# A change to a kernel

A Trainium2 kernel in raw Bass. Each change is traced through the code before it is run; then its result is given, and at the end why.

## The inputs

From the reference program:

~~~python
kernel_name = 'mk_adj_preln_d1_adj_r2_5f6166'
_drawn_inputs = setup_inputs
def setup_inputs(seed: int=0):
    np.random.seed(seed)
    _w = jnp.asarray
    def _rec_inputs():
        import jax
        import jax.numpy as jnp
        _gk = jax.random.key(seed)
        x = 7.22e-05 + 1 * jax.random.normal(jax.random.fold_in(_gk, 1), (64, 128, 1024), jnp.float32)
        _a = jax.random.bernoulli(jax.random.fold_in(_gk, 2), 0.03125, (128, 128))
        _a = jnp.logical_or(_a, jnp.swapaxes(_a, -1, -2))
        _a = jnp.logical_or(_a, jnp.eye(128, dtype=bool))
        _af = _a.astype(jnp.float32)
        _af = _af * jax.random.uniform(jax.random.fold_in(_gk, 3), (128, 128), jnp.float32, 0.05, 0.27663)
        adj = _af
        return (x, adj)
    x, adj = _rec_inputs()
    def _L0_gnn_setup():
        import jax, jax.numpy as jnp
        import numpy as np
        N, B, T = (1024, 16, 128)
        key = jax.random.key(seed)
        k1, k2, k3, k4 = jax.random.split(key, 4)
        x = jax.random.normal(k1, (B, T, N), dtype=jnp.float32)
        weight = jax.random.normal(k2, (T, T), dtype=jnp.float32) * (1.0 / np.sqrt(T))
        bias = jax.random.normal(k3, (T,), dtype=jnp.float32) * 0.01
        u = jax.random.uniform(k4, (N * N, 2), dtype=jnp.float32, minval=1e-06, maxval=1.0 - 1e-06)
        gumbel = -jnp.log(-jnp.log(u))
        return {'x': x, 'weight': weight, 'bias': bias, 'gumbel': gumbel}
    _L0_gnn_all = _L0_gnn_setup()
    _L0_gnn_in = {k: v for k, v in _L0_gnn_all.items() if k in ('bias', 'gumbel')}
    del _L0_gnn_all
    return {'x': x, 'adj': adj, 'L0_gnn_bias': _L0_gnn_in['bias'], 'L0_gnn_gumbel': _L0_gnn_in['gumbel']}
def setup_inputs(seed=0):
    import zlib
    import numpy as np
    out = dict(_drawn_inputs(seed))
    spreads = {}
    factors = {'L0_gnn_bias': 6.683, 'L0_gnn_gumbel': 5.902}
    for name, (base, spread) in spreads.items():
        noise = np.random.default_rng([zlib.crc32(name.encode()), seed]).standard_normal(out[name].shape)
        drawn = base * np.exp(spread * noise) if base else spread * noise
        out[name] = jnp.asarray(drawn.astype(out[name].dtype))
    for name, factor in factors.items():
        out[name] = (out[name] * factor).astype(out[name].dtype)
    return out
~~~

## The kernel

This version passes the check below. Parts that the changes do not touch are left out, as marked.

~~~python
from contextlib import ExitStack
import concourse.bass as bass
from concourse import mybir
ALU = mybir.AluOpType
ACT = mybir.ActivationFunctionType
AX_X = mybir.AxisListType.X
F32 = mybir.dt.float32
F16 = mybir.dt.float16
P = 128
BODY1 = 16
KEPT = (0, 8)
KEEP_AFTER = (4, 11)
NORM_GROUPS = tuple((j, 2) for j in range(0, BODY1, 2))
LAST_GROUPS = NORM_GROUPS[:-1] + ((BODY1 - 2, 1), (BODY1 - 1, 1))
POOLED = (1, 3, 6)
BODY = 8
RESIDENT = 0
GUMBEL_SLOTS = 7
POOL_MARGINS = 6
EPS = 1e-5
NORM_MIN = 1e-12
TINY = 1e-30
COMMON_SCALE = 0.125
W_SCALE = 1024.0
Y_SCALE = 256.0
A_SCALE = 2.0 ** 14
Q_MIN = 1e-6
def gnn_kernel(nc, x, adj, bias, gumbel, out):
    B, T, N = x.shape
    C = N // P
    H = 512
    TRIPS1, TRIPS = B // BODY1, B // BODY
    NG, HS = len(NORM_GROUPS), 8
    PAIRS = BODY // 2
    HC = C // 2
    NK, QC = len(KEPT), 2
# ... lines 37 to 39 left out
    with ExitStack() as ctx:
        def sb(name, shape, dt=F32):
            return ctx.enter_context(nc.sbuf_tensor(name, shape, dt))
        def sem(name):
            return ctx.enter_context(nc.semaphore(name))
        xring = sb("xring", [P, BODY, N])
        hring = sb("hring", [P, 5, N])
        ybuf = sb("ybuf", [P, 7, N])
        zbuf = sb("zbuf", [P, 4, N])
        obuf = sb("obuf", [P, 4, N])
# ... lines 50 to 58 left out
        w_unit = sb("w_unit", [P, P])
# ... lines 60 to 94 left out
        sq = zbuf[:, 2, :]
        x1 = ([xring[:, k, :] for k in range(8)] + [ybuf[:, k, :] for k in range(7)] + [obuf[:, 0, :]])
        gum7 = a16[:, :, :, :, :].bitcast(F32).rearrange("p k m c n -> p (k m c n)").rearrange(
            "p (r n) -> p r n", r=GUMBEL_SLOTS)
        gum = [gum7[:, k, :] for k in range(GUMBEL_SLOTS)] + [
            obuf[:, 2:4, :].rearrange("p a n -> p (a n)")]
        g0, g1 = ([g.rearrange("p (d g) -> p g d", g=2)[:, k, :] for g in gum] for k in (0, 1))
        margin = g0
        h1 = [hring[:, k, :] for k in range(4)] + [zbuf[:, k, :] for k in (1, 2, 3)] + [obuf[:, 1, :]]
        def tile16(half, mat, k):
            return a16[:, half, mat, 2 * k:2 * k + 2, :].rearrange("p c n -> p (c n)")
        sim_flat = xring[:, 4:8, :].rearrange("p a n -> p (a n)")
        sim_start = [sum(C - 1 - m for m in range(k)) * P for k in range(C)]
        def sim_copy(k, c):
            a = sim_start[k] + (c - k - 1) * P
            return sim_flat[:, a:a + P]
        masked = [tile16(half, mat, k) for half, mat in ((0, 5), (1, 5), (1, 3), (1, 4)) for k in (0, 1)]
        count16 = [tile16(c // 4, 1 + c // 2 % 2, c % 2) for c in range(C)]
        squares = a16[:, 0, 0, :, :].bitcast(F32).rearrange("p c n -> p (c n)")
        first_h = {4: hring[:, 0, :], 5: hring[:, 1, :]}
        rows_hi, rows_lo = xring[:, 4:8, :], xring[:, 0:4, :]
        spare = hring[:, 3:5, :].rearrange("p a (b n) -> p (a b) n", b=2)
        side = hring[:, 3, 0:H]
        x_first = {j: obuf[:, j % 4, :] for j in range(2, BODY)}
        z = zbuf[:, :, :].rearrange("p a (b n) -> p (a b) n", b=2)
        y16 = ybuf[:, :, :].bitcast(F16).rearrange("p a n -> p (a n)").rearrange(
            "p (q k u n) -> p q k u n", q=2, k=2, u=7)
        h32 = hring[:, 2, :]
        h16 = [hring[:, k, :].bitcast(F16).rearrange("p (k n) -> p k n", k=2) for k in (0, 1)]
        o = [[obuf[:, 2 * q + b, :] for b in (0, 1)] for q in (0, 1)]
        LO, HI = slice(0, H), slice(H, N)
        ps = ctx.enter_context(nc.psum_tensor("ps", [P, 8, H], F32))
        pair = [ps[:, 2 * k:2 * k + 2, :].rearrange("p a n -> p (a n)") for k in range(4)]
        ps_avg = pair[0]
        ps_xw1 = pair[1]
        ps_w = ps[:, 7, :]
        ps_back = [ps[:, g % 2, g // 2 * QC * P:(g // 2 + 1) * QC * P] for g in range(C // QC)]
        ps_sim = [pair[k] for k in (2, 0, 1, 3)] * 2
        ps_sym = [pair[k] for k in (2, 0, 1, 3)]
        ps_com = [pair[2], pair[0]]
        ps_diag = pair[1]
        ps_top = [ps[:, 6, :], ps[:, 0, :]]
        ps_q = pair[2]
        ps_a, ps_b, ps_d = ([ps[:, 3 * q + k, :] for q in (0, 1)] for k in range(3))
        ps_xw2 = pair[3]
        FIRST_OUT = ((0, LO, ps_a[0]), (1, LO, ps_b[0]), (0, HI, ps_d[0]), (1, HI, ps_a[1]))
        s_consts = sem("consts_loaded")
        s_bias = sem("bias_loaded")
        s_x1 = [sem(f"x1_loaded{j}") for j in range(BODY1)]
        s_gum = [sem(f"gumbel_loaded{k}") for k in range(C)]
        s_x2 = [sem(f"x2_loaded{j}") for j in range(BODY)]
        s_store = [sem(f"stored{k}") for k in range(4)]
        s_ident = sem("ident_built")
# ... lines 148 to 192 left out
        s_cnt = sem("top_count_read")
        s_k0 = sem("k0_ready")
        s_kap = sem("kappa_chain")
        s_wout = sem("w_out_ready")
        s_e = sem("root_ready")
        s_a32 = sem("a32_ready")
        s_t = sem("t_ready")
        s_ahi = sem("a_high_ready")
        s_alo = sem("a_low_ready")
        s_xf = {j: sem(f"x_first_loaded{j}") for j in range(2, BODY)}
        s_first = sem("first_pair_block_read")
        s_fh = sem("first_h_ready")
        s_spill = sem("xw_of_batch_4_stored")
        s_h32 = sem("h32_ready")
        s_hhi = sem("h_high_ready")
        s_hlo = sem("h_low_ready")
        s_xw2 = sem("xw2_ready")
        s_z = sem("z_ready")
        s_zs = sem("z_sums_ready")
        s_yhi = sem("y_high_ready")
        s_y = sem("y_ready")
        s_mm = sem("product_ready")
        s_v = sem("partial_sum_read")
        s_c = sem("block_read")
        s_out = sem("out_ready")
        s_xbias = sem("last_x_with_bias")
        s_end = sem("last_half_ready")
        block = ctx.enter_context(nc.Block())
        def before(i, j):
            return sum(k not in EARLY for k in range(1, j)) if isinstance(i, int) and i == 0 else (
                (BODY - 1) * i + j - 1 - len(EARLY))
        ALL_NORMS = NG * TRIPS1 + len(LAST_GROUPS)
        parts = [p5[:, 24 * k:24 * k + 24].rearrange("p (b k) -> p b k", b=2) for k in range(len(POOLED))]
# ... lines 226 to 232 left out
        def pooled(i, g):
            return g == POOLED[0] or g in POOLED and not (isinstance(i, int) and i == TRIPS1 - 1)
        def plain(i, q):
            if isinstance(i, int) and i == TRIPS1 - 1:
                return plain3[{0: 0, 2: 1, 3: 0, 4: 2, 5: 1, 6: 0}[q]]
            rank = [k for k in range(NG) if k not in POOLED].index(q)
            return plain3[2 if rank == NG - len(POOLED) - 1 else rank % 2]
        def moments_before(g, i):
            return sum(n for k, (_, n) in enumerate(groups_of(i)[:g]) if not pooled(i, k))
        def chain_before(g, i):
            return sum(13 if pooled(i, k) else 3 for k in range(g))
        MOMENTS, CHAIN = BODY1 - 2 * len(POOLED), 3 * NG + 10 * len(POOLED)
        def groups_of(i):
            return LAST_GROUPS if isinstance(i, int) and i == TRIPS1 - 1 else NORM_GROUPS
        def norm_group(j, i=0):
            return [a + n > j for a, n in groups_of(i)].index(True)
        GROUPS = ((0, 2), (2, 1), (3, 2), (5, 2))
        A12 = 6
        EARLY = (1, 4, 5)
        FIRST, SECOND = (0, A12, 1, 2), (3, 4, 5, 6)
        @block.sync
        def _(sp):
            for q in s_store:
                sp.sem_inc(q, 16)
            sp.dma_start(w[:], adj).then_inc(s_consts, 16)
            sp.dma_start(x1[0], x[0]).then_inc(s_x1[0], 16)
            sp.dma_start(x1[1], x[1]).then_inc(s_x1[1], 16)
            sp.dma_start(bias_sb[:], bias_col).then_inc(s_bias, 16)
            for j in range(2, BODY1):
                sp.dma_start(x1[j], x[j]).then_inc(s_x1[j], 16)
            def load1(i, j):
                sp.wait_ge(s_h, BODY1 * (i - 1) + j + 1)
                sp.dma_start(x1[j], x[BODY1 * i + j]).then_inc(s_x1[j], 16)
            def load_gumbel(c):
                sp.dma_start(gum[c], gumbel_rows[c]).then_inc(s_gum[c], 16)
            with sp.Fori(1, TRIPS1 - 1) as i:
                for j in range(BODY1):
                    load1(i, j)
            for j in range(BODY1):
                load1(TRIPS1 - 1, j)
            for c in range(C):
                load_gumbel(c)
            sp.wait_ge(s_adj, C)
            for j in range(2, BODY):
                if j > 5:
                    sp.wait_ge(s_hhi, j - 5)
                sp.dma_start(x_first[j], x[j]).then_inc(s_xf[j], 16)
            sp.wait_ge(s_t, 4)
            for j in (0, 1, 2, 3):
                sp.dma_start(xring[:, j, :], x[j]).then_inc(s_x2[j], 16)
            sp.wait_ge(s_alo, 11)
            for j in (4, 5, 6, 7):
                sp.dma_start(xring[:, j, :], x[j]).then_inc(s_x2[j], 16)
            def store_and_reload(i, j, more):
                sp.wait_ge(s_out, BODY * i + j + 1)
                sp.dma_start(out[BODY * i + j], o[j // 2 % 2][j % 2]).then_inc(s_store[j % 4], 16)
                if more:
                    sp.dma_start(xring[:, j, :], x[BODY * (i + 1) + j]).then_inc(s_x2[j], 16)
            with sp.Fori(0, TRIPS - 1) as i:
                for j in range(BODY):
                    store_and_reload(i, j, True)
            for j in range(BODY - 2):
                store_and_reload(TRIPS - 1, j, False)
            sp.wait_ge(s_end, 1)
            sp.dma_start(out[B - 1][:, HI], o[1][1][:, HI]).then_inc(s_store[3], 16)
            store_and_reload(TRIPS - 1, BODY - 2, False)
            sp.wait_ge(s_end, 2)
            sp.dma_start(out[B - 1][:, LO], o[1][1][:, LO]).then_inc(s_store[3], 16)
            for k, q in enumerate(s_store):
                sp.wait_ge(q, 16 * (B // 4 + (2 if k == 3 else 1)))
        @block.gpsimd
        def _(pool):
# ... lines 305 to 389 left out
            def z_sums(r):
                pool.wait_ge(s_z, 2 * r + 2)
                pool.wait_ge(s_y, 4 * r + 4)
                nc.gpsimd.tensor_tensor(z[:, 4, :], z[:, 0, :], z[:, 3, :], ALU.add).then_inc(s_zs, 1)
                pool.wait_ge(s_zs, 4 * r + 1)
                nc.gpsimd.tensor_tensor(z[:, 5, :], z[:, 4, :], z[:, 1, :], ALU.subtract).then_inc(s_zs, 1)
                nc.gpsimd.tensor_tensor(z[:, 6, :], z[:, 1, :], z[:, 0, :], ALU.subtract).then_inc(s_zs, 1)
                pool.wait_ge(s_zs, 4 * r + 2)
                nc.gpsimd.tensor_tensor(z[:, 7, :], z[:, 2, :], z[:, 5, :], ALU.subtract).then_inc(s_zs, 1)
            def roots(n, a, b):
                pool.wait_ge(s_degmin, 2 * n + 2)
                nc.gpsimd.tensor_tensor(q_raw[:, a:b], degree_min[:, a:b], neg_quarter[:, a:b],
                                        ALU.pow).then_inc(s_qraw, 1)
# ... lines 403 to 411 left out
        def _(act):
            def relu1(i, j):
                act.wait_ge(s_norm, NG * (i + 1) + norm_group(j, i) + 1)
                last = (j + BODY1 - HS) % BODY1
                trip = i + 1 if j >= HS else i
                act.wait_ge(s_hpe, BODY1 * trip + last + 1)
                t = BODY1 * i + j
                nc.scalar.activation(h1[j % HS], x1[j], ACT.Relu, bias=nbias[:, bass.ds(t, 1)],
                                     scale=rstd[:, bass.ds(t, 1)]).then_inc(s_h, 1)
            def keep(n):
                act.wait_ge(s_xw1, n + 1)
                nc.scalar.activation(xw_res[:, bass.ds(n, 1), :].rearrange("p a n -> p (a n)"),
                                     ps_xw1, ACT.Copy).then_inc(s_xw1used, 1)
            act.wait_ge(s_wchain, 5)
            nc.scalar.activation(w_unit[:], w_inv[:], ACT.Copy).then_inc(s_w, 1)
            act.sem_inc(s_xw1used, 1)
            act.sem_inc(s_v, 3)
            def relus(i):
                for j in range(BODY1):
                    relu1(i, j)
                    if j in KEEP_AFTER and not (isinstance(i, int) and j == KEEP_AFTER[1]):
                        keep(NK * i + KEEP_AFTER.index(j))
# ... lines 434 to 436 left out
            def relu2_wide(i, q, b):
                i, q = i + q // PAIRS, q % PAIRS
                j = 2 * q + b
                n = (BODY - 1) * i + j - 1
                first = isinstance(i, int) and i == 0 and j in x_first
                src = x_first[j] if first else xring[:, j, :]
                if first:
                    act.wait_ge(s_xf[j], 16)
                else:
                    act.wait_ge(s_x2[j], 16 * (i + 1))
                act.wait_ge(s_hlo, before(i, j) + 1)
                back = (3 if q == 1 else 2) if b == 0 else (1 if q == 0 else 2)
                act.wait_ge(s_xw2, n + 3 - back)
                t = BODY * i + j
                nc.scalar.activation(h32, src, ACT.Relu, bias=nbias[:, bass.ds(t, 1)],
                                     scale=rstd[:, bass.ds(t, 1)]).then_inc(s_h32, 1)
            def relu2_high(i, q, b):
                i, q = i + q // PAIRS, q % PAIRS
                j = 2 * q + b
                first = isinstance(i, int) and i == 0 and j in x_first
                src = x_first[j] if first else xring[:, j, :]
                t = BODY * i + j
                nc.scalar.activation(h16[b][:, 0, :], src, ACT.Relu, bias=nbias[:, bass.ds(t, 1)],
                                     scale=rstd[:, bass.ds(t, 1)]).then_inc(s_hhi, 1)
            def relu2(i, q, b):
                if 2 * (q % PAIRS) + b != RESIDENT:
                    relu2_wide(i, q, b)
                    relu2_high(i, q, b)
            def z_of(i, q, b):
                i, q = i + q // PAIRS, q % PAIRS
                j, r = 2 * q + b, PAIRS * i + q
                if b == 0:
                    act.wait_ge(s_y, 4 * r + 4)
                if isinstance(i, int) and i == 0 and j == EARLY[1]:
                    src = xw_res[:, 0:1, :].rearrange("p a (m n) -> p (a m) n", m=2)
                elif j == RESIDENT:
                    src = xw_res[:, bass.ds(i, 1), :].rearrange("p a (m n) -> p (a m) n", m=2)
                else:
                    act.wait_ge(s_xw2, (BODY - 1) * i + j + 2)
                    src = ps_xw2.rearrange("p (m n) -> p m n", m=2)
                dst = z[:, 1:3, :] if b == 0 else z[:, 0:4:3, :]
                nc.scalar.activation(dst, src, ACT.Copy, scale=Y_SCALE / W_SCALE).then_inc(s_z, 1)
            def y_high_first(u):
                act.wait_ge(s_z, 2)
                nc.scalar.activation(y16[:, 0, 0, u, :], z[:, (u + 1) % 4, :], ACT.Copy).then_inc(s_yhi, 1)
            def y_high(i, q, g):
                i, q = i + q // PAIRS, q % PAIRS
                r = PAIRS * i + q
                if g == 0:
                    act.wait_ge(s_z, 2 * r + 1)
                    act.wait_ge(s_mm, 7 * (r + 1))
                elif g == 1:
                    act.wait_ge(s_z, 2 * r + 2)
                else:
                    act.wait_ge(s_zs, 4 * r + 2 * g - 2)
                a, n = GROUPS[g]
                nc.scalar.activation(y16[:, q % 2, 0, a:a + n, :], z[:, a + 1:a + 1 + n, :],
                                     ACT.Copy).then_inc(s_yhi, 1)
            def partial(i, q, k):
                r = PAIRS * i + q
                later = isinstance(r, int) and r == 2
                if k == 0 and later:
                    act.wait_ge(s_alo, 12)
                elif k == (2 if later else 0):
                    act.wait_ge(s_store[2 * (q % 2)], 16 * ((PAIRS // 2) * i + q // 2 + 1))
                    act.wait_ge(s_store[2 * (q % 2) + 1], 16 * ((PAIRS // 2) * i + q // 2 + 1))
                if k == 1:
                    act.wait_ge(s_c, 4 * r + 6)
                made = (1, 3, 4) if isinstance(r, int) and r == 1 else (1, 2, 3)
                act.wait_ge(s_mm, 14 + 7 * r + made[k])
                dst = (side if later else o[q % 2][0][:, 0:H], p5[:], o[q % 2][0][:, H:N])[k]
                src = (ps_b, ps_d, ps_b)[k][q % 2]
                nc.scalar.activation(dst, src, ACT.Identity, bias=bias_sb[:, 0:1],
                                     scale=w_out[:, 0:1]).then_inc(s_v, 1)
            def act_pair(i, q, ahead1, ahead2):
# ... lines 512 to 524 left out
                if ahead1:
                    y_high(i, q + 1, 2)
                    y_high(i, q + 1, 3)
            def copied(c):
                act.wait_ge(s_com, c + 1)
                nc.scalar.activation(count16[c][:, (c + 1) * P:], ps_com[c % 2][:, (c + 1) * P:],
                                     ACT.Copy).then_inc(s_copy, 1)
            def relu_first(j):
                act.wait_ge(s_xf[j], 16)
                act.wait_ge(s_xw2, j)
                nc.scalar.activation(first_h[j], x_first[j], ACT.Relu, bias=nbias[:, j:j + 1],
                                     scale=rstd[:, j:j + 1]).then_inc(s_fh, 1)
            for g in range(C // QC):
                if g == 0:
                    act.wait_ge(s_havg, TRIPS1)
                elif g == HC // QC:
                    act.wait_ge(s_hpe, BODY1 * (TRIPS1 + 1))
                m = slice(g * QC * P, (g + 1) * QC * P)
# ... lines 543 to 549 left out
            for c in range(C - 1):
# ... lines 551 to 553 left out
                                     ACT.Copy).then_inc(s_simcopy, 1)
                if c == 1:
                    z_of(0, 0, 0)
                elif 2 <= c <= 5:
                    y_high_first(c - 2)
            for c in range(0, C, 2):
                act.wait_ge(s_sym, c + 1)
                nc.scalar.activation(nmask[:, c, :], ps_sym[c % 4], ACT.Sign,
                                     accum_out=row_count[:, c:c + 1]).then_inc(s_mask[0], 1)
            relu2(0, 1, 0)
            copied(0)
            relu2(0, 1, 1)
            copied(1)
            z_of(0, 1, 0)
            y_high(0, 1, 0)
            copied(2)
            z_of(0, 1, 1)
            y_high(0, 1, 1)
            copied(3)
            relu_first(4)
            copied(4)
            y_high(0, 1, 2)
            copied(5)
            y_high(0, 1, 3)
            copied(6)
            relu_first(5)
            act.wait_ge(s_xw2, 6)
            nc.scalar.activation(xw_res[:, 0, :], ps_xw2, ACT.Copy).then_inc(s_spill, 1)
            def square(rows, k, half, c):
                if k == 0 and half == 0 and c == 0:
                    act.wait_ge(s_kap, 3)
                act.wait_ge(s_e, C * k + HC * half + c + 1)
                r = rows[:, c, half * H:(half + 1) * H]
                nc.scalar.activation(r, r, ACT.Square, scale=kappa[:, 0:1]).then_inc(s_a32, 1)
            def high(mat, src):
                nc.scalar.activation(a16[:, 0, mat, :, :], src, ACT.Copy).then_inc(s_ahi, 1)
            def first_out(n):
                b, m, bank = FIRST_OUT[n]
                act.wait_ge(s_mm, 14 + 4 + n)
                nc.scalar.activation(o[0][b][:, m], bank, ACT.Identity, bias=bias_sb[:, 0:1],
                                     scale=w_out[:, 0:1]).then_inc(s_first, 1)
# ... lines 595 to 604 left out
            act.wait_ge(s_bias, 16)
            act.wait_ge(s_fh, 2)
            first_out(0)
            first_out(1)
            relu2(0, 3, 0)
            act.wait_ge(s_t, 1)
            high(3, spare)
            first_out(2)
            first_out(3)
            act.wait_ge(s_t, 2)
            high(4, rows_hi[:, :, LO])
            relu2_wide(0, 3, 1)
            act.wait_ge(s_hhi, 3)
            partial(0, 1, 0)
            relu2_high(0, 3, 1)
            partial(0, 1, 1)
            act.wait_ge(s_t, 3)
            high(5, rows_hi[:, :, HI])
            partial(0, 1, 2)
            act.wait_ge(s_t, 4)
            act.wait_ge(s_mm, 14 + 3)
            high(6, spare)
# ... lines 627 to 637 left out
            for q in range(PAIRS):
                act_pair(TRIPS - 1, q, q + 1 < PAIRS, q + 2 < PAIRS)
        @block.tensor
        def _(pe):
            pe.sem_inc(s_hpe, BODY1)
# ... lines 643 to 646 left out
            nc.tensor.matmul(ps_w[:, 0:P], ones[:], w_abs, start=True, stop=True)
            nc.tensor.matmul(ps_w[:, P:P + 1], w_abs, ones[:, 0:1], start=True, stop=True,
                             skip_group_check=True).then_inc(s_wsum, 1)
            for m in range(2):
                nc.tensor.matmul(ps_avg[:, m * H:m * H + P], zeros[:], ones[:], start=True, stop=True,
                                 skip_group_check=True)
            def stay_awake(dst, n, start=True):
                for _ in range(n):
                    nc.tensor.matmul(dst, zeros[:], ones[:], start=start, stop=True, skip_group_check=True)
            pe.wait_ge(s_w, 1)
            def kept(i, j):
                h = h1[j % HS]
                pe.wait_ge(s_h, BODY1 * i + j + 1)
                pe.wait_ge(s_xw1used, NK * i + KEPT.index(j) + 1)
                for c in range(C):
                    mm = nc.tensor.matmul(ps_xw1[:, c * P:(c + 1) * P], h[:, c * P:(c + 1) * P], w_unit[:],
                                          start=True, stop=True, skip_group_check=True)
                mm.then_inc(s_xw1, 1)
            def turned_sums(i):
                for j in range(BODY1):
                    h = h1[j % HS]
                    if j in KEPT and not (isinstance(i, int) and i > 0 and j == KEPT[1]):
                        kept(i, j)
                    pe.wait_ge(s_h, BODY1 * i + j + 1)
                    if j == 1 and isinstance(i, int) and i == 0:
                        for c in range(C):
                            mm = nc.tensor.matmul(ps_xw2[:, c * P:(c + 1) * P], h[:, c * P:(c + 1) * P], w_unit[:],
                                                  start=True, stop=True, skip_group_check=True)
                        mm.then_inc(s_xw2, 1)
                    for c in range(C):
                        mm = nc.tensor.matmul(ps_avg[:, c * P:(c + 1) * P], h[:, c * P:(c + 1) * P], ident[:],
                                              start=False, stop=True, is_transpose=True, skip_group_check=True)
                        if j == BODY1 - 1 and c == HC - 1:
                            mm.then_inc(s_havg, 1)
                    mm.then_inc(s_hpe, 1)
            turned_sums(0)
            with pe.Fori(1, TRIPS1 - 1) as i:
                turned_sums(i)
            turned_sums(TRIPS1 - 1)
            kept(TRIPS1 - 1, KEPT[1])
            def first_xw(j):
                pe.wait_ge(s_fh, EARLY.index(j))
                for c in range(C):
                    mm = nc.tensor.matmul(ps_xw2[:, c * P:(c + 1) * P], first_h[j][:, c * P:(c + 1) * P], w_unit[:],
                                          start=True, stop=True, skip_group_check=True)
                return mm
            def sim_part(c, a, b):
                return nc.tensor.matmul(ps_sim[c][:, a:b], xn[:, c * P:(c + 1) * P], xn[:, a:b], start=True, stop=True,
                                        skip_group_check=True)
            def sim_direct(c):
                if c == 2:
                    pe.wait_ge(s_xw1used, NK * TRIPS1 + 1)
                elif c == 3:
                    pe.wait_ge(s_z, 1)
                elif c >= 4:
                    pe.wait_ge(s_adj, c - 3)
                for m in range(2):
                    a, b = max(c * P, m * H), (m + 1) * H
                    if a < b:
                        sim_part(c, a, b)
            def turned_back(g):
                pe.wait_ge(s_xnT, g + 1)
                if g >= 2:
                    pe.wait_ge(s_xn, g - 1)
                for k in range(QC):
                    c = g * QC + k
                    mm = nc.tensor.transpose(ps_back[g][:, k * P:(k + 1) * P], xnT[:, c * P:(c + 1) * P], ident[:])
                mm.then_inc(s_back, 1)
            def first_row(g):
                pe.wait_ge(s_xn, g + 1)
                return sim_part(0, g * QC * P, (g + 1) * QC * P)
            stay_awake(ps[:, 5, 0:P], 2)
            turned_back(0)
            stay_awake(ps[:, 5, 0:P], 2)
            turned_back(1)
            first_row(0)
            turned_back(2)
            first_row(1)
            turned_back(3)
            first_row(2)
            first_row(3).then_inc(s_sim, 1)
            sim_direct(1)
            for c in range(1, C):
                pe.wait_ge(s_simcopy, c)
                for k in range(c):
                    mm = nc.tensor.transpose(ps_sim[c][:, k * P:(k + 1) * P], sim_copy(k, c), ident[:])
                mm.then_inc(s_sim, 1)
                if c + 1 < C:
                    sim_direct(c + 1)
            def sym_start(c):
                if c % 2 == 0:
                    for m in (LO, HI):
                        nc.tensor.matmul(ps_sym[c % 4][:, m], ident16[:], adjm[:, c, m], start=True, stop=False,
                                         skip_group_check=True)
                nc.tensor.matmul(ps_sym[c % 4][:, c * P:(c + 1) * P], ident16[:], ident16[:],
                                 start=(c % 2 == 1), stop=False, skip_group_check=True)
            def sym_part(c, k):
                return nc.tensor.matmul(ps_sym[c % 4][:, k * P:(k + 1) * P], adjm[:, k, c * P:(c + 1) * P], ident16[:],
                                        start=(c % 2 == 1 and k == (0 if c >= HC else HC)), stop=True, skip_group_check=True)
# ... lines 746 to 764 left out
            def turn(n):
                pe.wait_ge(s_colmax, n + 1)
                nc.tensor.transpose(ps_top[n][0:1, 0:P], col2[:, n:n + 1], ident[:]).then_inc(s_topT, 1)
            def spread(n):
                pe.wait_ge(s_top, n + 1)
                nc.tensor.matmul(ps_top[n][:, P:P + 1], ones[0:1, :], top[:, n:n + 1], start=True, stop=True,
                                 skip_group_check=True).then_inc(s_topb, 1)
            def xw_of(i, q, b):
                i, q = i + q // PAIRS, q % PAIRS
                j = 2 * q + b
                if j == RESIDENT:
                    return
                pe.wait_ge(s_hlo, before(i, j) + 2)
                if isinstance(i, int) and i == 0 and j == 2:
                    pe.wait_ge(s_w16, 2)
                pe.wait_ge(s_z, BODY * i + j)
                if isinstance(i, int) and i == 0 and j == 2:
                    pe.wait_ge(s_cnt, 1)
                for c in range(C):
                    for hk, wk in ((0, 0), (0, 1), (1, 0)):
                        mm = nc.tensor.matmul(ps_xw2[:, c * P:(c + 1) * P], h16[b][:, hk, c * P:(c + 1) * P],
                                              w16[:, wk, :], start=(hk == wk == 0), stop=(hk == 1),
                                              skip_group_check=True)
                mm.then_inc(s_xw2, 1)
            pe.wait_ge(s_mask[0], 3)
            pe.wait_ge(s_mask[1], 3)
            def counted(c):
                if c >= 2:
                    pe.wait_ge(s_m, c - 1)
                for k in range(C):
# ... lines 795 to 797 left out
                    for m in (0, 1):
                        a, b = max(c * P, m * H), (m + 1) * H
                        if a < b:
                            mm = nc.tensor.matmul(ps_com[c % 2][:, a:b], nmask[:, k, c * P:(c + 1) * P],
                                                  nmask[:, k, a:b], start=(k == 0), stop=(k == C - 1),
                                                  skip_group_check=True)
                return mm
            def mirrored(c):
                pe.wait_ge(s_copy, c)
                for k in range(c):
                    mm = nc.tensor.matmul(ps_com[c % 2][:, k * P:(k + 1) * P], count16[k][:, c * P:(c + 1) * P],
                                          ident16[:], start=True, stop=True, skip_group_check=True)
                return mm
            def squared(c, half):
                pe.wait_ge(s_m, c + 1 + (half if c == C - 1 else 0))
                for k in range(half * HC, (half + 1) * HC):
                    mk = masked[c][:, k * P:(k + 1) * P]
                    mm = nc.tensor.matmul(ps_diag[:, k * P:(k + 1) * P], mk, mk, start=(c == 0 and k % HC == 0),
                                          stop=(c == C - 1), skip_group_check=True)
                return mm
            counted(0).then_inc(s_com, 1)
            turn(0)
            for c in range(1, C):
                counted(c)
                if c >= 2:
                    for half in (0, 1):
                        squared(c - 2, half)
                mirrored(c).then_inc(s_com, 1)
                if c == 1:
                    spread(0)
                    xw_of(0, 1, 0)
                if c == 2:
                    xw_of(0, 1, 1)
            for half in (0, 1):
                squared(C - 2, half)
            for half in (0, 1):
                squared(C - 1, half).then_inc(s_diag, 1)
            pe.wait_ge(s_z, 4)
            first_xw(4).then_inc(s_xw2, 1)
            stay_awake(ps[:, 1, 0:P], 2)
            def q_row(half):
                for c in range(half * HC, (half + 1) * HC):
                    mm = nc.tensor.matmul(ps_q[:, c * P:(c + 1) * P], qf[:, c:c + 1].broadcast_to([P, P]), ident[:],
                                          start=True, stop=True, skip_group_check=True)
                mm.then_inc(s_qrow, 1)
# ... lines 843 to 848 left out
            pe.wait_ge(s_spill, 1)
            first_xw(5).then_inc(s_xw2, 1)
            pe.wait_ge(s_ahi, 1)
            stay_awake(ps[:, 1, 0:P], 4)
            def product(q, u, mat, bank, start):
                for c in range(HC):
                    for yk, ak in ((0, 0), (0, 1), (1, 0)):
                        mm = nc.tensor.matmul(bank[q % 2], y16[:, q % 2, yk, u, c * P:(c + 1) * P],
                                              a16[:, ak, mat, c, :], start=(start and c == yk == ak == 0),
                                              stop=(c == HC - 1 and yk == 1), skip_group_check=True)
                mm.then_inc(s_mm, 1)
# ... lines 860 to 875 left out
            def second_pair():
                def made(mat):
                    pe.wait_ge(s_alo, 9 + SECOND.index(mat))
                pe.wait_ge(s_y, 9)
                pe.wait_ge(s_c, 8)
# ... lines 881 to 931 left out
        def _(dve):
# ... lines 933 to 936 left out
            def stats_of(i, q):
# ... lines 938 to 940 left out
                for j in (2 * q, 2 * q + 1):
                    dve.wait_ge(s_x1[j], 16 * (i + 1))
                    to = parts[POOLED.index(q)][:, j % 2, :] if by_pool else plain(i, q)[:, j % 2, :]
                    for m in range(2):
                        nc.vector.bn_stats(to[:, 6 * m:6 * m + 6],
                                           x1[j][:, m * H:(m + 1) * H]).then_inc(s_bn4 if by_pool else s_bn, 1)
                if not by_pool:
                    dve.wait_ge(s_norm, NG * i + q + 1)
# ... lines 949 to 958 left out
            dve.wait_ge(s_wchain, 3)
            nc.vector.reciprocal(w_unit[:], w_inv[:]).then_inc(s_wchain, 1)
            dve.wait_ge(s_wchain, 4)
            nc.vector.scalar_tensor_tensor(out=w_inv[:], in0=w_unit[:], scalar=W_SCALE, in1=w[:], op0=ALU.mult,
# ... lines 963 to 975 left out
                dve.wait_ge(s_norm, NG * TRIPS1)
                dve.wait_ge(s_bn, 2 * (MOMENTS * (TRIPS1 - 1) + j - 1))
                nc.vector.bn_aggr(moments[:, j, :], stats[:, j % 4, :]).then_inc(s_mom, 1)
            def margin_of(c):
                dve.wait_ge(s_gum[c], 16)
                nc.vector.tensor_tensor(margin[c], g1[c], g0[c], ALU.subtract).then_inc(s_margin, 1)
            dve.wait_ge(s_norm, ALL_NORMS)
            for c in range(C - POOL_MARGINS):
                margin_of(c)
            def squares_of(g):
                dve.wait_ge(s_ST, g + 1)
                for c in range(g * QC, (g + 1) * QC):
                    m = slice(c * P, (c + 1) * P)
                    nc.vector.scalar_tensor_tensor(out=sq[:, m], in0=ST[:, m], scalar=1.0 / B ** 2, in1=ST[:, m],
                                                   op0=ALU.mult, op1=ALU.mult,
                                                   accum_out=norm2[:, c:c + 1]).then_inc(s_n2, 1)
                dve.wait_ge(s_n2, (g + 1) * QC)
                cols = slice(g * QC, (g + 1) * QC)
                nc.vector.tensor_scalar(norm2[:, cols], norm2[:, cols], NORM_MIN ** 2, None, ALU.max).then_inc(s_n2s, 1)
            def scaled(g):
                dve.wait_ge(s_rn, g + 1)
                m = slice(g * QC * P, (g + 1) * QC * P)
                by_chunk = rnorm[:, g * QC:(g + 1) * QC].rearrange("p (c o) -> p c o", o=1).broadcast_to([P, QC, P])
                nc.vector.scalar_tensor_tensor(out=xnT[:, m].rearrange("p (c n) -> p c n", c=QC),
                                               in0=ST[:, m].rearrange("p (c n) -> p c n", c=QC), scalar=1.0 / B,
                                               in1=by_chunk, op0=ALU.mult, op1=ALU.mult).then_inc(s_xnT, 1)
# ... lines 1002 to 1029 left out
            def top_of(n):
                dve.wait_ge(s_topT, n + 1)
                nc.vector.tensor_reduce(top[:, n:n + 1], ps_top[n][0:1, 0:P], AX_X, ALU.max).then_inc(s_top, 1)
            def h_low(i, q, b):
                i, q = i + q // PAIRS, q % PAIRS
                j = 2 * q + b
                if j == RESIDENT:
                    return
                n = before(i, j)
                dve.wait_ge(s_h32, n + 1)
                dve.wait_ge(s_hhi, n + 1)
                nc.vector.tensor_tensor(h16[b][:, 1, :], h32, h16[b][:, 0, :], ALU.subtract).then_inc(s_hlo, 1)
            for c in range(C):
# ... lines 1043 to 1045 left out
            def y_low(i, q, g):
                i, q = i + q // PAIRS, q % PAIRS
                dve.wait_ge(s_yhi, 4 * (PAIRS * i + q) + g + 1)
                a, n = GROUPS[g]
                nc.vector.tensor_tensor(y16[:, q % 2, 1, a:a + n, :], z[:, a + 1:a + 1 + n, :],
                                        y16[:, q % 2, 0, a:a + n, :], ALU.subtract).then_inc(s_y, 1)
            def mask(c, m=slice(0, N)):
                dve.wait_ge(s_com, c + 1)
                if c < C - 1:
                    dve.wait_ge(s_copy, c + 1)
                nc.vector.scalar_tensor_tensor(out=masked[c][:, m], in0=ps_com[c % 2][:, m], scalar=COMMON_SCALE,
                                               in1=adjm[:, c, m], op0=ALU.mult, op1=ALU.mult).then_inc(s_m, 1)
            def degree_of(c):
                dve.wait_ge(s_diag, c // HC + 1)
                m = slice(c * P, (c + 1) * P)
                nc.vector.scalar_tensor_tensor(out=squares[:, m], in0=ps_diag[:, m], scalar=1.0, in1=ident[:],
                                               op0=ALU.mult, op1=ALU.mult,
                                               accum_out=degree[:, c:c + 1]).then_inc(s_deg, 1)
            def bound(n, a, b):
                dve.wait_ge(s_deg, b)
                nc.vector.tensor_scalar(degree_min[:, a:b], degree[:, a:b], TINY, None, ALU.max).then_inc(s_degmin, 1)
                nc.vector.tensor_scalar(has_deg[:, a:b], degree[:, a:b], 0.0, None, ALU.is_gt).then_inc(s_degmin, 1)
            def root(n, a, b):
                dve.wait_ge(s_degmin, 2 * n + 2)
                dve.wait_ge(s_qraw, n + 1)
                nc.vector.tensor_tensor(qf[:, a:b], q_raw[:, a:b], has_deg[:, a:b], ALU.mult).then_inc(s_q, 1)
            h_low(0, 1, 0)
            dve.wait_ge(s_edge, C)
            top_of(0)
            mask(0)
            dve.wait_ge(s_topb, 1)
            nc.vector.tensor_scalar(k0[:, 0:1], ps_top[0][:, P:P + 1], COMMON_SCALE, None, ALU.mult).then_inc(s_cnt, 1)
            dve.wait_ge(s_cnt, 1)
            nc.vector.tensor_scalar(w_count[:, 0:1], w_sum[:, 0:1], k0[:, 0:1], 1.0 / (A_SCALE * Y_SCALE), ALU.mult,
                                    ALU.mult).then_inc(s_cnt, 1)
            h_low(0, 1, 1)
            mask(1)
            y_low(0, 1, 0)
            mask(2)
            mask(3)
            y_low(0, 1, 1)
            mask(4)
            y_low(0, 1, 2)
            mask(5)
            mask(6)
# ... lines 1091 to 1103 left out
            def rooted(rows, k, half, c):
                e, m = HC * k + c, (LO, HI)[half]
                nc.vector.scalar_tensor_tensor(out=rows[:, c, m], in0=masked[e][:, m], scalar=qf[:, e:e + 1],
                                               in1=ps_q[:, m], op0=ALU.mult, op1=ALU.mult).then_inc(s_e, 1)
            def low_part(k, mat, rows, half, part):
                a, b = 2 * part, 2 * part + 2
                dve.wait_ge(s_ahi, 2 * k + part + 1)
                nc.vector.tensor_tensor(a16[:, 1, mat, a:b, :], rows[:, a:b, half * H:(half + 1) * H],
                                        a16[:, 0, mat, a:b, :], ALU.subtract).then_inc(s_alo, 1)
            def low(n, mat, src):
                dve.wait_ge(s_ahi, n + 5)
                nc.vector.tensor_tensor(a16[:, 1, mat, :, :], src, a16[:, 0, mat, :, :],
                                        ALU.subtract).then_inc(s_alo, 1)
# ... lines 1117 to 1134 left out
            def rooted_two(rows, k, half, part):
                rooted(rows, k, half, 2 * part)
                rooted(rows, k, half, 2 * part + 1)
# ... lines 1138 to 1155 left out
            nc.vector.tensor_tensor(rows_hi[:, :, LO], rows_lo[:, :, HI], spare, ALU.subtract).then_inc(s_t, 1)
            h_low(0, 3, 0)
            low(4, 3, spare)
            low(5, 4, rows_hi[:, :, LO])
# ... lines 1160 to 1167 left out
            def upper0(i, q):
                r, ob = PAIRS * i + q, o[q % 2][0]
                dve.wait_ge(s_mm, 14 + 7 * r + (5 if isinstance(r, int) and r == 1 else 4))
                dve.wait_ge(s_v, 3 * r + 3)
                nc.vector.scalar_tensor_tensor(out=ob[:, HI], in0=ps_d[q % 2], scalar=w_out[:, 0:1], in1=ob[:, HI],
                                               op0=ALU.mult, op1=ALU.add).then_inc(s_c, 1)
            def upper1(i, q):
                r, ob = PAIRS * i + q, o[q % 2][1]
                if isinstance(r, int) and r == 1:
                    dve.wait_ge(s_hhi, 4)
                dve.wait_ge(s_mm, 14 + 7 * r + (6 if isinstance(r, int) and r == 1 else 5))
                dve.wait_ge(s_v, 3 * r + 2)
                nc.vector.scalar_tensor_tensor(out=ob[:, HI], in0=ps_b[q % 2], scalar=w_out[:, 0:1], in1=p5[:],
                                               op0=ALU.mult, op1=ALU.add).then_inc(s_c, 1)
            def add_x(i, q, b):
                j, ob = 2 * q + b, o[q % 2][b]
                if j >= 2 or not isinstance(i, int) or i > 0:
                    dve.wait_ge(s_c, 8 + 4 * (PAIRS * i + q) + 3 + b)
                else:
                    dve.wait_ge(s_first, 3 + b)
                dve.wait_ge(s_x2[j], 16 * (i + 1))
                nc.vector.tensor_tensor(ob, ob, xring[:, j, :], ALU.add).then_inc(s_out, 1)
            def lower0(i, q):
                r, ob = PAIRS * i + q, o[q % 2][0]
                part = side if isinstance(r, int) and r == 2 else ob[:, LO]
                dve.wait_ge(s_mm, 14 + 7 * r + 6)
                nc.vector.scalar_tensor_tensor(out=ob[:, LO], in0=ps_a[q % 2], scalar=w_out[:, 0:1], in1=part,
                                               op0=ALU.mult, op1=ALU.add).then_inc(s_c, 1)
            def lower1(i, q):
                r, ob = PAIRS * i + q, o[q % 2][1]
                dve.wait_ge(s_mm, 14 + 7 * r + 7)
                nc.vector.tensor_scalar(ob[:, LO], ps_b[q % 2], w_out[:, 0:1], bias_sb[:, 0:1], ALU.mult,
                                        ALU.add).then_inc(s_c, 1)
# ... lines 1201 to 1243 left out
            last, xl, ob = TRIPS * PAIRS - 1, xring[:, BODY - 1, :], o[1][1]
            dve.wait_ge(s_hhi, before(TRIPS - 1, BODY - 1) + 1)
            dve.wait_ge(s_x2[BODY - 1], 16 * TRIPS)
            nc.vector.tensor_scalar(xl[:, LO], xl[:, LO], bias_sb[:, 0:1], None, ALU.add).then_inc(s_xbias, 1)
            upper0(TRIPS - 1, PAIRS - 1)
# ... lines 1249 to 1257 left out
_INS = ["x", "adj", "L0_gnn_bias", "L0_gnn_gumbel"]
_OUTS = [((64, 128, 1024), "float32")]
def kernel(**inputs):
# ... lines 1261 to 1266 left out
    for name in _INS:
        a = _np.ascontiguousarray(inputs[name])
        arrays[f"in_{name}_dram"] = a
        args.append(nc.dram_tensor(f"in_{name}_dram", a.shape, _mybir.dt.from_np(a.dtype), kind="ExternalInput").ap())
    for i, (shape, dtype) in enumerate(_OUTS):
        dt = _mybir.dt.from_np(_np.dtype(dtype))
        args.append(nc.dram_tensor(f"out_{i}_dram", shape, dt, kind="ExternalOutput").ap())
# ... lines 1274 to 1278 left out
~~~

## The check

Each version is built for the chip and then run in the instruction-level simulator with its race detector on. The run must end, and the outputs must be finite and agree with the reference within bounds. A version can fail by a data race, a semaphore race, a deadlock, NaN or inf, wrong values, a read of memory that it has not written, or a refusal by the build. The simulator fills memory that was never written with NaN and refuses most reads of bytes that still belong to an earlier tile. The race detector takes semaphore waits and drains, with what follows from them, as order. Queue order serves between TensorE's matmuls and transposes, except in the row-tile case below; on another engine it does not order a compute instruction's write after an earlier compute instruction's read, whatever the distance. It also counts as data races, when nothing orders them, two engines on one PSUM bank and 32-partition quadrant, reads included; two matmuls from different row tiles of one tiling mode into one bank and quadrant; and two Pool instructions in which different Q7 cores both read or both write the same 16 partitions, the cores being counted from each operand's start partition. A wait on an engine's compute instruction covers its earlier compute instructions. Most reads of SBUF or PSUM bytes last written under another tensor's name are refused, padding included.

## Change 1, to the kernel above

~~~diff
--- before.py
+++ after.py
@@ -115,7 +115,8 @@
         rows_hi, rows_lo = xring[:, 4:8, :], xring[:, 0:4, :]
         spare = hring[:, 3:5, :].rearrange("p a (b n) -> p (a b) n", b=2)
         side = hring[:, 3, 0:H]
-        x_first = {j: obuf[:, j % 4, :] for j in range(2, BODY)}
+        x_first = {j: obuf[:, j % 4, :] for j in range(3, BODY)}
+        xw_second = hring[:, 4, :]
         z = zbuf[:, :, :].rearrange("p a (b n) -> p (a b) n", b=2)
         y16 = ybuf[:, :, :].bitcast(F16).rearrange("p a n -> p (a n)").rearrange(
             "p (q k u n) -> p q k u n", q=2, k=2, u=7)
@@ -133,6 +134,7 @@
         ps_sym = [pair[k] for k in (2, 0, 1, 3)]
         ps_com = [pair[2], pair[0]]
         ps_diag = pair[1]
+        ps_second = pair[2]
         ps_top = [ps[:, 6, :], ps[:, 0, :]]
         ps_q = pair[2]
         ps_a, ps_b, ps_d = ([ps[:, 3 * q + k, :] for q in (0, 1)] for k in range(3))
@@ -199,7 +201,7 @@
         s_t = sem("t_ready")
         s_ahi = sem("a_high_ready")
         s_alo = sem("a_low_ready")
-        s_xf = {j: sem(f"x_first_loaded{j}") for j in range(2, BODY)}
+        s_xf = {j: sem(f"x_first_loaded{j}") for j in range(3, BODY)}
         s_first = sem("first_pair_block_read")
         s_fh = sem("first_h_ready")
         s_spill = sem("xw_of_batch_4_stored")
@@ -207,6 +209,7 @@
         s_hhi = sem("h_high_ready")
         s_hlo = sem("h_low_ready")
         s_xw2 = sem("xw2_ready")
+        s_second = sem("xw_of_batch_2_in_sbuf")
         s_z = sem("z_ready")
         s_zs = sem("z_sums_ready")
         s_yhi = sem("y_high_ready")
@@ -248,7 +251,7 @@
             return [a + n > j for a, n in groups_of(i)].index(True)
         GROUPS = ((0, 2), (2, 1), (3, 2), (5, 2))
         A12 = 6
-        EARLY = (1, 4, 5)
+        EARLY = (1, 2, 4, 5)
         FIRST, SECOND = (0, A12, 1, 2), (3, 4, 5, 6)
         @block.sync
         def _(sp):
@@ -273,9 +276,9 @@
             for c in range(C):
                 load_gumbel(c)
             sp.wait_ge(s_adj, C)
-            for j in range(2, BODY):
-                if j > 5:
-                    sp.wait_ge(s_hhi, j - 5)
+            for j in range(3, BODY):
+                if j == BODY - 1:
+                    sp.wait_ge(s_hhi, 1)
                 sp.dma_start(x_first[j], x[j]).then_inc(s_xf[j], 16)
             sp.wait_ge(s_t, 4)
             for j in (0, 1, 2, 3):
@@ -467,8 +470,11 @@
                 j, r = 2 * q + b, PAIRS * i + q
                 if b == 0:
                     act.wait_ge(s_y, 4 * r + 4)
-                if isinstance(i, int) and i == 0 and j == EARLY[1]:
+                if isinstance(i, int) and i == 0 and j == 4:
                     src = xw_res[:, 0:1, :].rearrange("p a (m n) -> p (a m) n", m=2)
+                elif isinstance(i, int) and i == 0 and j == 2:
+                    act.wait_ge(s_second, 1)
+                    src = xw_second.rearrange("p (m n) -> p m n", m=2)
                 elif j == RESIDENT:
                     src = xw_res[:, bass.ds(i, 1), :].rearrange("p a (m n) -> p (a m) n", m=2)
                 else:
@@ -560,12 +566,11 @@
                 act.wait_ge(s_sym, c + 1)
                 nc.scalar.activation(nmask[:, c, :], ps_sym[c % 4], ACT.Sign,
                                      accum_out=row_count[:, c:c + 1]).then_inc(s_mask[0], 1)
-            relu2(0, 1, 0)
+            relu2(0, 1, 1)
             copied(0)
-            relu2(0, 1, 1)
-            copied(1)
             z_of(0, 1, 0)
             y_high(0, 1, 0)
+            copied(1)
             copied(2)
             z_of(0, 1, 1)
             y_high(0, 1, 1)
@@ -614,7 +619,7 @@
             act.wait_ge(s_t, 2)
             high(4, rows_hi[:, :, LO])
             relu2_wide(0, 3, 1)
-            act.wait_ge(s_hhi, 3)
+            act.wait_ge(s_hhi, before(0, 6) + 1)
             partial(0, 1, 0)
             relu2_high(0, 3, 1)
             partial(0, 1, 1)
@@ -668,9 +673,9 @@
                     if j in KEPT and not (isinstance(i, int) and i > 0 and j == KEPT[1]):
                         kept(i, j)
                     pe.wait_ge(s_h, BODY1 * i + j + 1)
-                    if j == 1 and isinstance(i, int) and i == 0:
+                    if j in (1, 2) and isinstance(i, int) and i == 0:
                         for c in range(C):
-                            mm = nc.tensor.matmul(ps_xw2[:, c * P:(c + 1) * P], h[:, c * P:(c + 1) * P], w_unit[:],
+                            mm = nc.tensor.matmul((ps_xw2 if j == 1 else ps_second)[:, c * P:(c + 1) * P], h[:, c * P:(c + 1) * P], w_unit[:],
                                                   start=True, stop=True, skip_group_check=True)
                         mm.then_inc(s_xw2, 1)
                     for c in range(C):
@@ -685,7 +690,7 @@
             turned_sums(TRIPS1 - 1)
             kept(TRIPS1 - 1, KEPT[1])
             def first_xw(j):
-                pe.wait_ge(s_fh, EARLY.index(j))
+                pe.wait_ge(s_fh, j - 3)
                 for c in range(C):
                     mm = nc.tensor.matmul(ps_xw2[:, c * P:(c + 1) * P], first_h[j][:, c * P:(c + 1) * P], w_unit[:],
                                           start=True, stop=True, skip_group_check=True)
@@ -713,6 +718,8 @@
                     mm = nc.tensor.transpose(ps_back[g][:, k * P:(k + 1) * P], xnT[:, c * P:(c + 1) * P], ident[:])
                 mm.then_inc(s_back, 1)
             def first_row(g):
+                if g == 0:
+                    pe.wait_ge(s_second, 1)
                 pe.wait_ge(s_xn, g + 1)
                 return sim_part(0, g * QC * P, (g + 1) * QC * P)
             stay_awake(ps[:, 5, 0:P], 2)
@@ -775,10 +782,10 @@
                 if j == RESIDENT:
                     return
                 pe.wait_ge(s_hlo, before(i, j) + 2)
-                if isinstance(i, int) and i == 0 and j == 2:
+                if isinstance(i, int) and i == 0 and j == 3:
                     pe.wait_ge(s_w16, 2)
                 pe.wait_ge(s_z, BODY * i + j)
-                if isinstance(i, int) and i == 0 and j == 2:
+                if isinstance(i, int) and i == 0 and j == 3:
                     pe.wait_ge(s_cnt, 1)
                 for c in range(C):
                     for hk, wk in ((0, 0), (0, 1), (1, 0)):
@@ -825,7 +832,6 @@
                 mirrored(c).then_inc(s_com, 1)
                 if c == 1:
                     spread(0)
-                    xw_of(0, 1, 0)
                 if c == 2:
                     xw_of(0, 1, 1)
             for half in (0, 1):
@@ -982,6 +988,8 @@
             dve.wait_ge(s_norm, ALL_NORMS)
             for c in range(C - POOL_MARGINS):
                 margin_of(c)
+            dve.wait_ge(s_xw2, 4)
+            nc.vector.tensor_copy(xw_second, ps_second).then_inc(s_second, 1)
             def squares_of(g):
                 dve.wait_ge(s_ST, g + 1)
                 for c in range(g * QC, (g + 1) * QC):
@@ -1069,7 +1077,7 @@
                 dve.wait_ge(s_degmin, 2 * n + 2)
                 dve.wait_ge(s_qraw, n + 1)
                 nc.vector.tensor_tensor(qf[:, a:b], q_raw[:, a:b], has_deg[:, a:b], ALU.mult).then_inc(s_q, 1)
-            h_low(0, 1, 0)
+            h_low(0, 1, 1)
             dve.wait_ge(s_edge, C)
             top_of(0)
             mask(0)
@@ -1078,7 +1086,6 @@
             dve.wait_ge(s_cnt, 1)
             nc.vector.tensor_scalar(w_count[:, 0:1], w_sum[:, 0:1], k0[:, 0:1], 1.0 / (A_SCALE * Y_SCALE), ALU.mult,
                                     ALU.mult).then_inc(s_cnt, 1)
-            h_low(0, 1, 1)
             mask(1)
             y_low(0, 1, 0)
             mask(2)
@@ -1174,7 +1181,7 @@
             def upper1(i, q):
                 r, ob = PAIRS * i + q, o[q % 2][1]
                 if isinstance(r, int) and r == 1:
-                    dve.wait_ge(s_hhi, 4)
+                    dve.wait_ge(s_hhi, before(0, BODY - 1) + 1)
                 dve.wait_ge(s_mm, 14 + 7 * r + (6 if isinstance(r, int) and r == 1 else 5))
                 dve.wait_ge(s_v, 3 * r + 2)
                 nc.vector.scalar_tensor_tensor(out=ob[:, HI], in0=ps_b[q % 2], scalar=w_out[:, 0:1], in1=p5[:],
~~~

### Trace

1. The hunks, in the diff's order.
   - `x_first` now starts at j=3, and `xw_second = hring[:, 4, :]` is new.
   - `ps_second = pair[2]` is new: PSUM banks 4 and 5, all 128 partitions.
   - `s_xf` starts at 3, and the semaphore `s_second` is new.
   - `EARLY` becomes (1, 2, 4, 5), which alters `before`.
   - sync: the first x loads are j=3..7, and only j=7 waits `s_hhi` >= 1.
   - `z_of` for batch 2 waits `s_second` and reads `xw_second`; batch 4 is named outright.
   - ScalarE: `relu2(0, 1, 0)` goes, and `copied(1)` moves behind `y_high(0, 1, 0)`. The `partial` guard uses `before(0, 6) + 1`.
   - TensorE: `turned_sums` makes batch 2's product at j==2 into `ps_second`. `first_xw` waits `j - 3`. `first_row(0)` waits `s_second`. The `s_w16` and `s_cnt` waits move to j==3. `xw_of(0, 1, 0)` goes.
   - VectorE: a `tensor_copy` from `ps_second` after the margins; `h_low(0, 1, 0)` goes and `h_low(0, 1, 1)` moves up; `upper1` uses `before(0, 7) + 1`.

2. Counts of `before`. For i=0: `before(0,3)` = 0, `before(0,6)` = 1 (only k=3), `before(0,7)` = 2. For i=1, j=1: 7 + 1 - 1 - 4 = 4 - 1 = 3, and trip 0 makes wide/high/low for 3, 6 and 7, so three in all. These agree. The `partial` guard becomes `s_hhi` >= 2, meaning batch 6 has been read, and `upper1` waits for 3, meaning batch 7 has been read. Before the change these were 3 and 4 with one more batch, so the meaning is kept.

3. Does `dve.wait_ge(s_xw2, 4)` hang? The printed early increments number two, j==1 and j==2. The old code had `act.wait_ge(s_xw2, 6)` after products 1, 2, 3 and 4, and `z_of` waits `j + 2`, which is 3 for j=1 after a single product. The passing counts therefore need a start value of 2, given in unprinted lines. Then j==1 makes 3 and j==2 makes 4, both in trip 0, and the wait is met. The later numbers keep: batch 3 makes 5, batch 4 makes 6.

4. Later waits on `s_xw2`. `relu2_wide(0, 1, 1)` has n=2 and back=2, so it waits for 3, already met. `relu_first(4)` waits 4 and `relu_first(5)` waits 5. `first_xw(4)` waits `s_fh` >= 1 and `first_xw(5)` >= 2, the same numbers as the old `EARLY.index`. Nothing stalls here.

5. The x slots. Slots are j % 4 of `obuf`: 3→3, 4→0, 5→1, 6→2, 7→3. Only 3 and 7 now share one, and batch 7's load waits `s_hhi` >= 1, which is `relu2_high` of batch 3, the last reader of `x_first[3]`; the wide read is an earlier ScalarE instruction covered by that wait. Slot 2 has lost its batch-2 tenant, so the dropped wait for j=6 is not needed.

6. ScalarE order. `copied(0)` increments `s_copy` before `z_of(0, 1, 0)`. TensorE's `mirrored(1)` needs `s_copy` >= 1 only, and `xw_of(0, 1, 1)` needs `s_z` >= 3, reached by the z of batch 2, which no longer depends on `xw_of(0, 1, 0)`. VectorE's `mask(1)` waits `s_copy` >= 2, after `copied(1)`. No cycle appears in the printed lines.

7. `xw_second`'s bytes: `h1` uses `hring` rows 0 to 3, so row 4 is not one of its slots. `spare` covers rows 3 and 4, and its printed uses come in the root stage, after `z_of(0, 1, 0)`. Writers in the unprinted lines of the root stage cannot be checked. The copy is PSUM to SBUF on VectorE in fp32 with 1024 elements, which is a legal access: the Trainium skill's PSUM page lets VectorE read PSUM, and each matmul output of 128 columns stays within one bank.

8. Who else touches banks 4 and 5 between the j==2 product and the copy? `ps_avg` is pair[0], `ps_xw1` is pair[1], `ps_xw2` is pair[3]: all clear. `ps_sim[0]` is pair[2], and `first_row(0)` begins with `pe.wait_ge(s_second, 1)`, which closes that one. Yet before it on the TensorE queue stand
   `stay_awake(ps[:, 5, 0:P], 2)`
   `turned_back(0)`
   `stay_awake(ps[:, 5, 0:P], 2)`
   `turned_back(1)`
   and only then `first_row(0)`. `stay_awake` is a matmul of `zeros` with start=True into bank 5, columns 0 to 127, which is `ps_second[:, 512:640]`, inside what `tensor_copy(xw_second, ps_second)` reads.

9. Is the first `stay_awake` ordered after the copy? TensorE's waits before it, all printed, are those of `turned_sums(TRIPS1 - 1)` and `kept`: `s_h` up to 64 and `s_xw1used` up to 8. Both come from ScalarE's `relu1` and `keep`, which wait on `s_norm`, `s_hpe` and `s_xw1`. The copy stands behind `dve.wait_ge(s_norm, ALL_NORMS)`, two margins and their gumbel loads, and increments only `s_second`. Nothing that feeds those ScalarE waits comes from the copy: the norms it follows are done earlier. So the stay-awake matmuls have no edge from the copy.

10. Is the copy instead ordered after them? The copy waits `s_xw2` >= 4, reached in trip 0, so no edge exists that way either. The second `stay_awake` follows `turned_back(0)`, which waits `s_xnT` >= 1, produced by `scaled(0)`, later in VectorE's stream than the copy; that increment covers it. Only the first pair of matmuls is open. The PSUM page counts a TensorE write and a VectorE read on one bank and quadrant as a collision, and here they also share columns. Should the matmul land first, 128 columns of batch 2's product would be zeros.

11. Weighing. Counts, slots and the late waits close. The certain fault on every schedule is the first `stay_awake(ps[:, 5, 0:P], 2)` write against the VectorE read of `ps_second`, since the only guard sits in `first_row(0)`, too late. A happens-before detector should report it whichever lands first. The forecast is a data race on PSUM bank 5; wrong values would be the next guess.

Verdict before the run: it fails with a data race (chance of passing: 5 in 100).

### Result

The version failed with a data race.

~~~text
PsumBankConflict: PSUM bank conflict (core 0): DVE READ(ps) and the earlier PE WRITE(ps) both use PSUM bank 5, partitions 0-31, and nothing orders them: the earlier instruction is PE instruction #597 and engine DVE is only synchronized with PE instructions through #388.
Prior Instruction I-2649 :  PE Matmult out=[dt.float32@ps_set+2560:[[4096, 128], [1, 128]]] in=[dt.float32@ones_set:[[128, 128], [1, 128]], dt.float32@zeros_set:[[128, 128], [1, 128]]] start_tensor_calc=True stop_tensor_calc=True tile_size=(128, 128) tile_position=(0, 0) 
Current Instruction I-5102 : DVE TensorCopy wait:S[xw2_ready]>=4 out=[dt.float32@hring_set+4096:[[5120, 128], [1, 1024]]] in=[dt.float32@ps_set+2048:[[4096, 128], [1, 1024]]]  update:S[xw_of_batch_2_in_sbuf]++1
~~~

## Trying a fix

Steps 8 to 10 found it: PE #597 is the first `stay_awake(ps[:, 5, 0:P], 2)`, which writes bank 5. The DVE copy waits only for `s_xw2` >= 4, hence order through #388. The `s_second` wait must stand before this write, not in `first_row(0)`.

~~~diff
--- before.py
+++ after.py
@@ -719,8 +719,7 @@
                 mm.then_inc(s_back, 1)
             def first_row(g):
-                if g == 0:
-                    pe.wait_ge(s_second, 1)
                 pe.wait_ge(s_xn, g + 1)
                 return sim_part(0, g * QC * P, (g + 1) * QC * P)
+            pe.wait_ge(s_second, 1)
             stay_awake(ps[:, 5, 0:P], 2)
             turned_back(0)
~~~

The copy finishes before either bank 5 warm-up, and the same wait covers `first_row(0)`. The copy needs the norms, two margins and `s_xw2` >= 4, none of them from later TensorE work, so no cycle arises. `mask(1)` waits `s_copy` >= 2, behind the read of `xw_second`, before VectorE reaches the root stage. The main risk is a left-out user of `hring` row 4 between the copy and `z_of(0, 1, 0)`. A pass is likely. Chance of passing: 77 in 100.

The patched version passed the check.

The pass confirms the missing edge and a real cure: the copy now precedes every bank 5 warm-up, though it was not run on a chip. TensorE gives up only running the first two warm-up matmuls beside or before the copy: `turned_back(0)` and all behind it already waited for `s_xnT` >= 1, which `scaled(0)` raises later in VectorE's stream than the copy. The cause's "waits only for `s_xw2` >= 4, hence order through #388" is false: `dve.wait_ge(s_norm, ALL_NORMS)` and the gumbel waits precede it too, and by the loops #388 lies beyond trip 0. "Must stand" is too strong: dropping the first `stay_awake(ps[:, 5, 0:P], 2)` would also remove this conflict, since the later bank 5 warm-up and `first_row(0)` already follow the copy through `s_xnT`.

## Why change 1 failed

The rule is that of the check and of the Trainium skill's PSUM page: a TensorE write and a VectorE read of one bank and quadrant need an order between them, whatever columns they touch. Before the change `ps_second` did not exist, so no copy read bank 5 there.

A chip could be harmed: the page says such a pair, overlapping in time, raises `PSUM_COLLISION` with mostly wrong reads, and a `start=True` matmul of zeros landing first erases 128 columns of batch 2's product.

The trace in hindsight. The trace's forecast was right. Steps 8 to 10 decided it.

Step 9 has a false statement, harmless here: "TensorE's waits before it, all printed, are those of" `turned_sums` and `kept`. `pe.wait_ge(s_w, 1)` is another printed wait, and left-out lines follow `pe.sem_inc(s_hpe, BODY1)`.

Step 3's start value of 2 for `s_xw2` rested on left-out lines; the copy reached its read in the failing run, and the patched version ran to its end. The pass showed no conflict from step 7's unseen writers of `hring` row 4, in the simulator only.

To carry over. When a change parks a product in a PSUM bank until another engine copies it out, list every later access by other engines to that bank and its quadrants, TensorE's dummy matmuls of zeros among them, and check that each is ordered after the copy, by a wait for the copy itself or by one that follows from it.
